# A change to a kernel

A Trainium2 kernel in raw Bass. Each change is traced through the code before it is run; then its result is given, and at the end why.

## The inputs

From the reference program:

~~~python
kernel_name = 'mk_adj_resnorm_d1_adj_r2_788ee5'
_drawn_inputs = setup_inputs
def setup_inputs(seed: int=0):
    np.random.seed(seed)
    _w = jnp.asarray
    def _rec_inputs():
        import jax
        import jax.numpy as jnp
        _gk = jax.random.key(seed)
        x = -0.0002422 + 1 * jax.random.normal(jax.random.fold_in(_gk, 1), (32, 256, 512), jnp.float32)
        _a = jax.random.bernoulli(jax.random.fold_in(_gk, 2), 0.0625, (32, 256, 256))
        adj = _a.astype(jnp.int32)
        return (x, adj)
    x, adj = _rec_inputs()
    def _L0_gnn_setup():
        import jax, jax.numpy as jnp
        import numpy as np
        IN_DIM = 512
        OUT_DIM = 512
        BATCH = 128
        NUM_OBJS = 100
        key = jax.random.key(seed)
        k1, k2, k3, k4, k5 = jax.random.split(key, 5)
        stdv = 1.0 / np.sqrt(OUT_DIM)
        feature = jax.random.normal(k1, (BATCH, NUM_OBJS, IN_DIM), dtype=jnp.float32)
        graph = jax.random.randint(k2, (BATCH, NUM_OBJS, NUM_OBJS), 0, 2, dtype=jnp.int32)
        weight = jax.random.uniform(k3, (IN_DIM, OUT_DIM), dtype=jnp.float32, minval=-stdv, maxval=stdv)
        wq = jax.random.uniform(k4, (IN_DIM, OUT_DIM), dtype=jnp.float32, minval=-stdv, maxval=stdv)
        wk = jax.random.uniform(k5, (IN_DIM, OUT_DIM), dtype=jnp.float32, minval=-stdv, maxval=stdv)
        return {'feature': feature, 'graph': graph, 'weight': weight, 'wq': wq, 'wk': wk}
    _L0_gnn_all = _L0_gnn_setup()
    _L0_gnn_in = {k: v for k, v in _L0_gnn_all.items() if k in ('weight', 'wq', 'wk')}
    del _L0_gnn_all
    return {'x': x, 'adj': adj, 'L0_gnn_weight': _L0_gnn_in['weight'], 'L0_gnn_wq': _L0_gnn_in['wq'], 'L0_gnn_wk': _L0_gnn_in['wk']}
def setup_inputs(seed=0):
    import zlib
    import numpy as np
    out = dict(_drawn_inputs(seed))
    spreads = {}
    factors = {}
    for name, (base, spread) in spreads.items():
        noise = np.random.default_rng([zlib.crc32(name.encode()), seed]).standard_normal(out[name].shape)
        drawn = base * np.exp(spread * noise) if base else spread * noise
        out[name] = jnp.asarray(drawn.astype(out[name].dtype))
    for name, factor in factors.items():
        out[name] = (out[name] * factor).astype(out[name].dtype)
    return out
~~~

## The kernel

This version passes the check below. Parts that the changes do not touch are left out, as marked.

~~~python
from contextlib import ExitStack
import concourse.bass as bass
from concourse import mybir
ALU = mybir.AluOpType
ACT = mybir.ActivationFunctionType
F32 = mybir.dt.float32
F32R = mybir.dt.float32r
I32 = mybir.dt.int32
P = 128
EPS = 1e-5
P1, P7, P6, P5, P2, P3, P4 = range(7)
HALVES = 14
DONE = {(P2, 0): 1, (P1, 0): 2, (P1, 1): 3, (P7, 0): 4, (P6, 0): 5, (P6, 1): 6, (P7, 1): 7, (P5, 0): 8,
        (P5, 1): 9, (P2, 1): 10, (P3, 0): 11, (P3, 1): 12, (P4, 0): 13, (P4, 1): 14}
COPIES = 6
SUMS = 3
A11, A12, A21, A22 = range(4)
A_ORDER = (A11, A21, A12, A22)
S1, S2, S3, S4 = range(4)
S_ORDER = (S3, S2, S1, S4)
B11, B12, B21, B22, T1, T2, T3, D4 = range(8)
W_ORDER = (T1, T3, T2, D4)
G_PLACE = {B11: 0, B21: 1, B22: 2, T1: 3, T2: 4, T3: 5, D4: 6}
def gnn_resnorm(nc: bass.Bass, x, x_t, adj_t, w, wq_t, wk_t, out):
    B, N, D = x.shape
    PAIRS = B // 2
    K = D // P
    M = N // P
    R = 2 * M
    assert D == 512 and 2 * N == 512 and PAIRS % 2 == 0 and PAIRS >= 4 and K == R
# ... lines 31 to 35 left out
    with ExitStack() as ctx:
        def sb(name, shape, dt=F32):
            return ctx.enter_context(nc.sbuf_tensor(name, shape, dt))
        def bank(name):
            return ctx.enter_context(nc.psum_tensor(name, [P, 2, N], F32))
        def sem(name):
            return ctx.enter_context(nc.semaphore(name))
# ... lines 43 to 52 left out
        xn = sb("xn", [P, 2, R, D])
# ... lines 54 to 57 left out
        v_hi = sb("v_hi", [P, R, 2, N], F32R)
        v_lo = sb("v_lo", [P, R, 2, N], F32R)
        soft = sb("soft", [P, R, N])
        p_hi = sb("p_hi", [P, R, N], F32R)
        p_lo = sb("p_lo", [P, R, N], F32R)
        squares = sb("squares", [P, D])
        g_hi = sb("g_hi", [P, 7, 2, N], F32R)
        g_lo = sb("g_lo", [P, 7, 2, N], F32R)
        w_hi = sb("w_hi", [P, 8, 2, N], F32R)
        w_lo = sb("w_lo", [P, 8, 2, N], F32R)
        neg_mean = sb("neg_mean", [P, R])
        square_sum = sb("square_sum", [P, R])
        var_eps = sb("var_eps", [P, R])
        rstd = sb("rstd", [P, R])
        minus_half = sb("minus_half", [P, R])
        c1, c2, c3, c22, c11, c21 = (parts[:, i] for i in range(6))
        w_raw, wq_raw = xn[:, 1], xn[:, 0]
        wk_raw = parts[:, 0:4].rearrange("q k j n -> q k (j n)")
        wq_hi, wq_lo = t_hi, t_lo
        wk_hi, wk_lo = a_hi[:, 1], a_lo[:, 1]
        def raw_block(raw, b):
            h, j = b // 2, b % 2
            return raw[:, 2 * h:2 * h + 2, j * N:(j + 1) * N]
        b12 = parts[:, 0]
        def quarter(x, k):
            return x[:, k // 2::2, k % 2]
        def g_sum(b):
            return xn[:, 0, b - T1].rearrange("q (j n) -> q j n", j=2)
        def w_sum(b):
            return raw_block(w_raw, {T1: B11, T2: B22, T3: B12, D4: B21}[b])
        chain = ctx.enter_context(nc.psum_tensor("chain", [P, 2, 2, N], F32))
        bank_y, bank_z = bank("bank_y"), bank("bank_z")
        chain_t, chain_v = chain[:, :, 0], chain[:, :, 1]
        ring = [chain[:, 0], chain[:, 1], bank_y[:], bank_z[:]]
        o_bank = [bank(f"o_bank{i}") for i in range(4)]
        s_bank, g_bank = o_bank[:2], o_bank
        x0_loaded = [sem(f"x0_loaded{k}") for k in range(4)]
        w_loaded = [sem(f"w_loaded{k}") for k in range(K)]
        wq_loaded = [sem(f"wq_loaded{k}") for k in range(K)]
        wk_loaded = [sem(f"wk_loaded{k}") for k in range(K)]
        xt_loaded, zeros_ready = sem("xt_loaded"), sem("zeros_ready")
        xn_loaded = [sem(f"xn_loaded{s}") for s in range(2)]
        adj_loaded = [sem(f"adj_loaded{s}") for s in range(2)]
        y_stored = [sem(f"y_stored{s}") for s in range(2)]
        w0_hi_ready, w_hi_ready, w_lo_ready = sem("w0_hi_ready"), sem("w_hi_ready"), sem("w_lo_ready")
        wt_summed, wt_hi_ready, wt_lo_ready = sem("wt_summed"), sem("wt_hi_ready"), sem("wt_lo_ready")
        qk_hi_ready, qk_lo_ready = sem("qk_hi_ready"), sem("qk_lo_ready")
        g_filled, g_hi_ready, g_lo_ready = sem("g_filled"), sem("g_hi_ready"), sem("g_lo_ready")
        b12_copied = sem("b12_copied")
        gt_summed, gt_hi_ready, gt_lo_ready = sem("gt_summed"), sem("gt_hi_ready"), sem("gt_lo_ready")
        a_hi_ready, a_lo_ready = sem("a_hi_ready"), sem("a_lo_ready")
        x_summed, s_hi_ready, s_lo_ready = sem("x_summed"), sem("s_hi_ready"), sem("s_lo_ready")
        filled, copied, summed = sem("filled"), sem("copied"), sem("summed")
        t0_filled, t_hi_ready, t_lo_ready = sem("t0_filled"), sem("t_hi_ready"), sem("t_lo_ready")
        v0_filled, v_hi_ready, v_lo_ready = sem("v0_filled"), sem("v_hi_ready"), sem("v_lo_ready")
        s_filled, o_filled = sem("s_filled"), sem("o_filled")
        masked, max_ready, exp_ready = sem("masked"), sem("max_ready"), sem("exp_ready")
        inv_ready, p_hi_ready, p_lo_ready = sem("inv_ready"), sem("p_hi_ready"), sem("p_lo_ready")
        added, mean_ready, squared = sem("added"), sem("mean_ready"), sem("squared")
        half_ready, var_ready, rstd_ready, normed = (
            sem("half_ready"), sem("var_ready"), sem("rstd_ready"), sem("normed"))
        def t_matrix(p):
            return 2 * p - 2
        def v_matrix(p):
            return 2 * p - 1
        block = ctx.enter_context(nc.Block())
        @block.sync
        def _(sp):
            def load_xt(p, second=False):
                if not second:
                    sp.wait_ge(x_summed, 4 * p - 4)
                sp.wait_ge(a_lo_ready, 4 * p)
                sp.dma_start(xt[:], x_t[p].rearrange("q (u k n) -> q u k n", u=4, k=2)).then_inc(xt_loaded, 16)
            def load_adj(p, slot):
                sp.dma_start(adj[:, slot], adj_t[p].rearrange("q (r n) -> q r n", r=R)).then_inc(adj_loaded[slot], 16)
            def load_xn(p, slot):
                sp.dma_start(xn[:, slot], x_rows[p]).then_inc(xn_loaded[slot], 16)
            def step(p, slot, stored, more=2):
                if more >= 2:
                    load_xt(p + 2)
                    sp.wait_ge(masked, 2 * p + 2)
                    load_adj(p + 2, slot)
                sp.wait_ge(normed, R * p)
                sp.dma_start(out_rows[p - 1], xn[:, 1 - slot]).then_inc(y_stored[1 - slot], 16)
                if more >= 1:
                    sp.wait_ge(y_stored[1 - slot], 16 * stored)
                    load_xn(p + 1, 1 - slot)
            x0 = x_t[0].rearrange("q (u k n) -> q u k n", u=4, k=2)
            for k in range(K):
                sp.dma_start(quarter(xt, k), quarter(x0, k)).then_inc(x0_loaded[k], 16)
                sp.dma_start(w_raw[:, k], w_rows[:, k]).then_inc(w_loaded[k], 16)
            for k in range(K):
                sp.dma_start(wq_raw[:, k], wq_rows[:, k]).then_inc(wq_loaded[k], 16)
                sp.dma_start(wk_raw[:, k], wk_rows[:, k]).then_inc(wk_loaded[k], 16)
            load_xt(1, second=True)
            load_adj(0, 0)
            load_adj(1, 1)
            sp.wait_ge(gt_lo_ready, 4)
            load_xn(0, 0)
            load_xt(2)
            sp.wait_ge(wt_lo_ready, 4)
            load_xn(1, 1)
            sp.wait_ge(masked, 2)
            load_adj(2, 0)
            step(1, 1, 1)
            step(2, 0, 1)
            with sp.Fori(1, PAIRS // 2 - 2) as i:
                step(2 * i + 1, 1, i + 1)
                step(2 * i + 2, 0, i + 1)
            step(PAIRS - 3, 1, PAIRS // 2 - 1)
            step(PAIRS - 2, 0, PAIRS // 2 - 1, more=1)
            step(PAIRS - 1, 1, PAIRS // 2, more=0)
            for r in range(R):
                sp.wait_ge(normed, R * (PAIRS - 1) + r + 1)
                sp.dma_start(out_rows[PAIRS - 1][:, r], xn[:, 1, r]).then_inc(y_stored[1], 16)
            sp.wait_ge(y_stored[0], 16 * (PAIRS // 2))
            sp.wait_ge(y_stored[1], 16 * (PAIRS // 2 - 1 + R))
        @block.tensor
        def _(pe):
            def add_chunk(dst, a, b, first, last, shared=False):
                nc.tensor.matmul(dst, a[0], b[0], start=first, stop=False, skip_group_check=shared)
                nc.tensor.matmul(dst, a[0], b[1], start=False, stop=False, skip_group_check=shared)
                return nc.tensor.matmul(dst, a[1], b[0], start=False, stop=last, skip_group_check=shared)
            LEFT = {P1: A11, P2: A12, P4: A22, P6: S2, P5: S1, P7: S3, P3: S4}
            RIGHT = {P1: B11, P2: B21, P4: D4, P6: T2, P5: T1, P7: T3, P3: B22}
            def opens(i, c):
                return i in (P1, P2) or (i, c) == (P7, 0)
            def closes(i):
                return i in (P2, P3, P4)
            def left_parts(i, slot):
                u = LEFT[i]
                if i in (P1, P2, P4):
                    return a_hi[:, slot, u], a_lo[:, slot, u]
                return s_hi[:, u], s_lo[:, u]
            def t_half(i, c, slot, to):
                xh, xl = left_parts(i, slot)
                b, cols = G_PLACE[RIGHT[i]], slice(c * P, (c + 1) * P)
                for k in range(2):
                    last = add_chunk(to[:, c], (g_hi[:, b, k, cols], g_lo[:, b, k, cols]),
                                     (xh[:, k], xl[:, k]), k == 0 and opens(i, c), k == 1 and closes(i), i != P2)
                last.then_inc(filled, 1)
            def v_half(i, c, slot, to):
                xh, xl = left_parts(i, slot)
                b, rows = RIGHT[i], slice(c * P, (c + 1) * P)
                for k in range(2):
                    last = add_chunk(to[:, c], (xh[:, k, rows], xl[:, k, rows]),
                                     (w_hi[:, b, k], w_lo[:, b, k]), k == 0 and opens(i, c), k == 1 and closes(i), i != P2)
                last.then_inc(filled, 1)
            def copy_taken(m, n):
                pe.wait_ge(copied, COPIES * m + n)
            def sum_taken(m, n):
                pe.wait_ge(summed, SUMS * m + n)
            def x_split(p, n):
                pe.wait_ge(a_lo_ready, 4 * p + n)
            def xs_split(p, n):
                pe.wait_ge(s_lo_ready, 4 * p - 4 + n)
            def fill_t(p, slot, first=False):
                m = t_matrix(p)
                if first:
                    pe.wait_ge(gt_lo_ready, 4)
                else:
                    sum_taken(m - 1, 2)
                x_split(p, 3)
                t_half(P2, 0, slot, bank_z)
                if not first:
                    pe.wait_ge(v_lo_ready, 4 * p - 2)
                t_half(P1, 0, slot, chain_t)
                t_half(P1, 1, slot, chain_t)
                if not first:
                    sum_taken(m - 1, 3)
                xs_split(p, 1)
                t_half(P7, 0, slot, bank_y)
                copy_taken(m, 1)
                xs_split(p, 2)
                t_half(P6, 0, slot, chain_t)
                copy_taken(m, 2)
                t_half(P6, 1, slot, chain_t)
                t_half(P7, 1, slot, bank_y)
                copy_taken(m, 3)
                xs_split(p, 3)
                t_half(P5, 0, slot, chain_t)
                copy_taken(m, 4)
                t_half(P5, 1, slot, chain_t)
                t_half(P2, 1, slot, bank_z)
                copy_taken(m, 5)
                xs_split(p, 4)
                t_half(P3, 0, slot, chain_t)
                copy_taken(m, 6)
                t_half(P3, 1, slot, chain_t)
                sum_taken(m, 1)
                x_split(p, 4)
                t_half(P4, 0, slot, bank_y)
                t_half(P4, 1, slot, bank_y)
# ... lines 251 to 275 left out
            def v0_parts(r, k):
                a, rows = (r // M) * 2 + k // 2, slice(r % M * P, (r % M + 1) * P)
                b, kk = k // 2 * 2, k % 2
                return ((a_hi[:, 0, a, kk, rows], a_lo[:, 0, a, kk, rows]),
                        (w_hi[:, b:b + 2, kk], w_lo[:, b:b + 2, kk]))
# ... lines 281 to 298 left out
            def fill_last_of_first_v():
                pe.wait_ge(gt_summed, 8)
                for k in range(K):
                    left, right = v0_parts(R - 1, k)
                    last = add_chunk(o_bank[3][:], left, right, k == 0, k == K - 1)
                last.then_inc(v0_filled, 1)
            def g_chunk(j, k):
                half, cols = j // 2, slice(j % 2 * P, (j % 2 + 1) * P)
                return add_chunk(g_bank[j][:], (wq_hi[:, k, half, cols], wq_lo[:, k, half, cols]),
                                 (wk_hi[:, k], wk_lo[:, k]), k == 0, k == K - 1)
            def fill_g():
                for k in range(K):
                    pe.wait_ge(qk_lo_ready, 2 * k + 2)
                    for j in range(2):
                        last = g_chunk(j, k)
                        if k == K - 1:
                            last.then_inc(g_filled, 1)
                for j in range(2, K):
                    for k in range(K):
                        last = g_chunk(j, k)
                    last.then_inc(g_filled, 1)
            def g_parts(k, j):
                kk, cols = k % 2, slice(j % 2 * P, (j % 2 + 1) * P)
                if k < 2 and j >= 2:
                    return p_hi[:, kk, cols], p_lo[:, kk, cols]
                b = G_PLACE[k // 2 * 2 + j // 2]
                return g_hi[:, b, kk, cols], g_lo[:, b, kk, cols]
            def fill_first_t():
                for k in range(K):
                    pe.wait_ge(g_lo_ready, (2, 4, 5, 6)[k])
                    h, kk = k // 2, k % 2
                    for j in range(K):
                        if k == 0 and j < R - 1:
                            pe.wait_ge(v_lo_ready, j + 1)
                        last = add_chunk(ring[j], g_parts(k, j), (a_hi[:, 0, h::2, kk], a_lo[:, 0, h::2, kk]),
                                         k == 0, k == K - 1)
                        if k == K - 1:
                            last.then_inc(t0_filled, 1)
            def fill_s(p, slot, first=False):
                for g in range(2):
                    pe.wait_ge(t_lo_ready, 4 if first else 4 * p + 3 + g)
                    if not first:
                        pe.wait_ge(added, R * p - R + g + 1)
                    for m in range(M):
                        rows = slice(m * P, (m + 1) * P)
                        for k in range(K):
                            u = 2 * g + k // 2
                            last = add_chunk(s_bank[g][:, m],
                                             (a_hi[:, slot, u, k % 2, rows], a_lo[:, slot, u, k % 2, rows]),
                                             (t_hi[:, u, k % 2], t_lo[:, u, k % 2]), k == 0, k == K - 1)
                    last.then_inc(s_filled, 1)
            def fill_o(p, first=False, last=False):
                for g in range(2):
                    pe.wait_ge(p_lo_ready, R * p + M * g + M)
                    if first:
                        pe.wait_ge(v_lo_ready, 4)
                    else:
                        pe.wait_ge(v_lo_ready, R * p + (2 if last and g == 0 else 3 + g))
                    for n in range(M):
                        rows = slice(n * P, (n + 1) * P)
                        for m in range(M):
                            t = g * M + m
                            last = add_chunk(o_bank[g * M + n][:], (p_hi[:, t, rows], p_lo[:, t, rows]),
                                             (v_hi[:, t], v_lo[:, t]), m == 0, m == M - 1)
                        last.then_inc(o_filled, 1)
            def step(p, slot, first=False):
                fill_t(p, slot, first)
                fill_o(p - 1, first)
                fill_s(p, slot)
                fill_v(p, slot, first)
            pe.wait_ge(zeros_ready, 1)
            for _ in range(7):
                nc.tensor.matmul(o_bank[1][:], s_hi[:, 0, 0, 0:P], s_hi[:, 0], start=True, stop=True)
            fill_first_v()
            fill_g()
            fill_first_t()
            fill_last_of_first_v()
            fill_s(0, 0, first=True)
            step(1, 1, first=True)
            step(2, 0)
            with pe.Fori(1, PAIRS // 2 - 1) as i:
                step(2 * i + 1, 1)
                step(2 * i + 2, 0)
            step(PAIRS - 1, 1)
            fill_o(PAIRS - 1, last=True)
        @block.scalar
        def _(act):
            def split_a(p, slot, k):
                if k == 0:
                    act.wait_ge(xt_loaded, 16 * p)
                a = A_ORDER[k]
                nc.scalar.copy(a_hi[:, slot, a], xt[:, a]).then_inc(a_hi_ready, 1)
            def split_s(p, s, first=False):
                act.wait_ge(x_summed, 4 * p - 4 + s + 1)
                if not first:
                    used_by = {S3: P7, S2: P6, S1: P5, S4: P3}[s]
                    act.wait_ge(filled, HALVES * v_matrix(p - 1) + DONE[used_by, 1])
                nc.scalar.copy(s_hi[:, s], xs[:, s]).then_inc(s_hi_ready, 1)
            def copy_part(m, i, c, src, dst, reader, first=False):
                if not first:
                    act.wait_ge(summed, SUMS * (m - 1) + reader)
                act.wait_ge(filled, HALVES * m + DONE[i, c])
                nc.scalar.copy(dst[:, c], src[:, c]).then_inc(copied, 1)
            def copy_p1(m, src, first=False):
                copy_part(m, P1, 0, src, c1, 2, first)
                copy_part(m, P1, 1, src, c1, 2, first)
            def copy_p6(m, src, first=False):
                copy_part(m, P6, 0, src, c2, 3, first)
                copy_part(m, P6, 1, src, c2, 3, first)
            def copy_p5(m, src, first=False):
                copy_part(m, P5, 0, src, c3, 1, first)
                copy_part(m, P5, 1, src, c3, 1, first)
            def split_t(p, u):
                m = t_matrix(p)
                if u == A12:
                    act.wait_ge(filled, HALVES * m + DONE[P3, 1])
                    whole = chain_t
                else:
                    act.wait_ge(summed, SUMS * m + {A22: 1, A11: 2, A21: 3}[u])
                    whole = {A22: c22, A11: c11, A21: c21}[u]
                nc.scalar.copy(t_hi[:, u], whole).then_inc(t_hi_ready, 1)
            def split_v(p, u):
                m = v_matrix(p)
                if u == A12:
                    act.wait_ge(filled, HALVES * m + DONE[P3, 1])
                    whole = chain_v
                else:
                    act.wait_ge(summed, SUMS * m + {A22: 1, A11: 2, A21: 3}[u])
                    whole = {A22: c22, A11: c11, A21: c21}[u]
                g, j = u // 2, u % 2
                nc.scalar.copy(v_hi[:, M * g:M * g + M, j], whole).then_inc(v_hi_ready, 1)
            def exponent(p, r):
                act.wait_ge(max_ready, R * p + r + 1)
                nc.scalar.activation(soft[:, r], soft[:, r], ACT.Exp, bias=neg_max[:, r:r + 1],
                                     scale=-1.0, accum_out=exp_sum[:, r:r + 1]).then_inc(exp_ready, 1)
            def split_p(p, r):
                if r == 0:
                    act.wait_ge(inv_ready, p + 1)
                nc.scalar.activation(p_hi[:, r], soft[:, r], ACT.Copy,
                                     scale=inv_sum[:, r:r + 1]).then_inc(p_hi_ready, 1)
            def centred_squares(p, slot, r, by_tile=False):
                if by_tile:
                    act.wait_ge(mean_ready, p + 1 + r)
                elif r == 0:
                    act.wait_ge(mean_ready, p + 1)
                if by_tile or r > 0:
                    act.wait_ge(squared, R * p + r)
                nc.scalar.activation(squares[:], xn[:, slot, r], ACT.Square, bias=neg_mean[:, r:r + 1],
                                     accum_out=square_sum[:, r:r + 1]).then_inc(squared, 1)
            def step(p, slot, more=True, first=False):
                m = t_matrix(p)
                copy_p1(m, chain_t, first)
                split_p(p - 1, 0)
                copy_p6(m, chain_t, first)
                split_p(p - 1, 1)
                copy_p5(m, chain_t, first)
                split_p(p - 1, 2)
                act.wait_ge(s_filled, 2 * p)
                split_t(p, A22)
                split_p(p - 1, 3)
                split_t(p, A11)
                split_t(p, A12)
                if more:
                    split_a(p + 1, 1 - slot, 0)
                split_t(p, A21)
                if more:
                    for k in range(1, 4):
                        split_a(p + 1, 1 - slot, k)
                for r in range(R):
                    centred_squares(p - 1, 1 - slot, r)
                exponent(p, 0)
                exponent(p, 1)
                m = v_matrix(p)
                copy_p1(m, chain_v)
                exponent(p, 2)
                copy_p6(m, chain_v)
                exponent(p, 3)
                copy_p5(m, chain_v)
                if more:
                    split_s(p + 1, S3)
                    split_s(p + 1, S2)
                else:
                    split_p(p, 0)
                    split_p(p, 1)
                act.wait_ge(o_filled, R * p)
                if more:
                    split_v(p, A22)
                    split_s(p + 1, S1)
                    split_v(p, A12)
                    split_v(p, A11)
                    split_s(p + 1, S4)
                    split_v(p, A21)
                else:
                    split_v(p, A12)
                    split_v(p, A11)
                    split_p(p, 2)
                    split_v(p, A22)
                    split_p(p, 3)
                    split_v(p, A21)
            def split_first_v(r):
                act.wait_ge(v0_filled, r + 1)
                nc.scalar.copy(v_hi[:, r], ring[r] if r < R - 1 else o_bank[3][:]).then_inc(v_hi_ready, 1)
            def split_g(j):
                act.wait_ge(g_filled, j + 1)
                if j < 2:
                    nc.scalar.mul(g_hi[:, G_PLACE[B11], j], g_bank[j][:, 0], -1.0).then_inc(g_hi_ready, 1)
                    nc.scalar.mul(p_hi[:, j], g_bank[j][:, 1], -1.0).then_inc(g_hi_ready, 1)
                    if j == 0:
                        act.wait_ge(qk_lo_ready, 2 * K)
                    nc.scalar.mul(b12[:, j], g_bank[j][:, 1], -1.0).then_inc(b12_copied, 1)
                else:
                    b = G_PLACE[B21]
                    nc.scalar.mul(g_hi[:, b:b + 2, j - 2], g_bank[j][:], -1.0).then_inc(g_hi_ready, 1)
            def split_gt(b):
                act.wait_ge(gt_summed, 2 * (b - T1) + 2)
                nc.scalar.copy(g_hi[:, G_PLACE[b]], g_sum(b)).then_inc(gt_hi_ready, 1)
            def split_wt(b):
                act.wait_ge(wt_summed, W_ORDER.index(b) + 1)
                nc.scalar.copy(w_hi[:, b], w_sum(b)).then_inc(wt_hi_ready, 1)
            def split_first_t(j):
                act.wait_ge(t0_filled, j + 1)
                nc.scalar.copy(t_hi[:, j // 2::2, j % 2], ring[j]).then_inc(t_hi_ready, 1)
            for k in range(K):
                act.wait_ge(x0_loaded[k], 16)
                nc.scalar.copy(quarter(a_hi[:, 0], k), quarter(xt, k)).then_inc(a_hi_ready, 1)
                if k > 0:
                    act.wait_ge(w_loaded[k], 16)
                    b = k // 2 * 2
                    nc.scalar.copy(w_hi[:, b:b + 2, k % 2],
                                   w_raw[:, k].rearrange("q (j n) -> q j n", j=2)).then_inc(w_hi_ready, 1)
            for k in range(K):
                act.wait_ge(wq_loaded[k], 16)
                act.wait_ge(wk_loaded[k], 16)
                nc.scalar.copy(wq_hi[:, k], wq_raw[:, k].rearrange("q (j n) -> q j n", j=2)).then_inc(qk_hi_ready, 1)
                nc.scalar.copy(wk_hi[:, k], wk_raw[:, k].rearrange("q (j n) -> q j n", j=2)).then_inc(qk_hi_ready, 1)
# ... lines 534 to 550 left out
            for r in range(R):
                exponent(0, r)
            act.wait_ge(gt_summed, 8)
            step(1, 1, first=True)
            step(2, 0)
            with act.Fori(1, PAIRS // 2 - 1) as i:
                step(2 * i + 1, 1)
                step(2 * i + 2, 0)
            step(PAIRS - 1, 1, more=False)
            for r in range(R):
                centred_squares(PAIRS - 1, 1, r, by_tile=True)
        @block.vector
        def _(dve):
            def rest(dst, whole, hi):
                return nc.vector.tensor_tensor(dst, whole, hi.bitcast(F32), ALU.subtract)
            def sum_c22(m):
                dve.wait_ge(copied, COPIES * m + 6)
                dve.wait_ge(filled, HALVES * m + DONE[P7, 1])
                nc.vector.tensor_tensor(c22, c3, bank_y[:], ALU.add).then_inc(summed, 1)
            def sum_c11(m):
                dve.wait_ge(copied, COPIES * m + 2)
                dve.wait_ge(filled, HALVES * m + DONE[P2, 1])
                nc.vector.tensor_tensor(c11, c1, bank_z[:], ALU.add).then_inc(summed, 1)
            def sum_c21(m):
                dve.wait_ge(copied, COPIES * m + 4)
                dve.wait_ge(filled, HALVES * m + DONE[P4, 1])
                nc.vector.tensor_tensor(c21, c2, bank_y[:], ALU.add).then_inc(summed, 1)
            T_AT, V_AT = {A22: 1, A11: 2, A12: 3, A21: 4}, {A22: 1, A12: 2, A11: 3, A21: 4}
            V_LAST = {A12: 1, A11: 2, A22: 3, A21: 4}
            def split_t(p, u):
                dve.wait_ge(t_hi_ready, 4 * p + T_AT[u])
                whole = {A22: c22, A11: c11, A12: chain_t, A21: c21}[u]
                rest(t_lo[:, u], whole, t_hi[:, u]).then_inc(t_lo_ready, 1)
            def split_v(p, u, at=V_AT):
                dve.wait_ge(v_hi_ready, 4 * p + at[u])
                whole = {A22: c22, A11: c11, A12: chain_v, A21: c21}[u]
                rows, j = slice(u // 2 * M, u // 2 * M + M), u % 2
                rest(v_lo[:, rows, j], whole, v_hi[:, rows, j]).then_inc(v_lo_ready, 1)
            def mask(p, slot, turn, g):
                if g == 0:
                    dve.wait_ge(adj_loaded[slot], 16 * turn + 16)
                dve.wait_ge(s_filled, 2 * p + g + 1)
                nc.vector.scalar_tensor_tensor(
                    out=soft[:, g * M:(g + 1) * M], in0=adj[:, slot, g * M:(g + 1) * M], scalar=0.0,
                    in1=s_bank[g][:], op0=ALU.not_equal, op1=ALU.mult).then_inc(masked, 1)
            def relu_max(p, r):
                dve.wait_ge(masked, 2 * p + r // M + 1)
                nc.vector.tensor_scalar(soft[:, r], soft[:, r], 0.0, None, ALU.min, ALU.min,
                                        accum_out=neg_max[:, r:r + 1]).then_inc(max_ready, 1)
            def invert(p):
                dve.wait_ge(exp_ready, R * p + R)
                nc.vector.reciprocal(inv_sum[:], exp_sum[:]).then_inc(inv_ready, 1)
            def split_p(p, r):
                if r == 0:
                    dve.wait_ge(inv_ready, p + 1)
                dve.wait_ge(p_hi_ready, R * p + r + 1)
                nc.vector.scalar_tensor_tensor(
                    out=p_lo[:, r], in0=soft[:, r], scalar=inv_sum[:, r:r + 1],
                    in1=p_hi[:, r].bitcast(F32), op0=ALU.mult, op1=ALU.subtract).then_inc(p_lo_ready, 1)
            def residual(p, slot, turn, r):
                if r == 0:
                    dve.wait_ge(xn_loaded[slot], 16 * turn + 16)
                dve.wait_ge(o_filled, R * p + r + 1)
                nc.vector.scalar_tensor_tensor(
                    out=xn[:, slot, r], in0=o_bank[r][:].rearrange("q j n -> q (j n)"), scalar=1.0,
                    in1=xn[:, slot, r], op0=ALU.mult, op1=ALU.add,
                    accum_out=y_sum[:, r:r + 1]).then_inc(added, 1)
            def means(p):
                dve.wait_ge(added, R * p + R)
                nc.vector.tensor_scalar_mul(neg_mean[:], y_sum[:], -1.0 / D).then_inc(mean_ready, 1)
            def variances(p):
                dve.wait_ge(squared, R * p + R)
                nc.vector.tensor_scalar(var_eps[:], square_sum[:], 1.0 / D, EPS, ALU.mult,
                                        ALU.add).then_inc(var_ready, 1)
            def normalise(p, slot, r):
                if r == 0:
                    dve.wait_ge(rstd_ready, p + 1)
                nc.vector.tensor_scalar(xn[:, slot, r], xn[:, slot, r], neg_mean[:, r:r + 1], rstd[:, r:r + 1],
                                        ALU.add, ALU.mult).then_inc(normed, 1)
            def step(p, slot, turn, more=True):
                before = turn if slot == 1 else turn - 1
                m = t_matrix(p)
                split_p(p - 1, 0)
                split_p(p - 1, 1)
                sum_c22(m)
                split_p(p - 1, 2)
                dve.wait_ge(v_lo_ready, 4 * p)
                sum_c11(m)
                split_t(p, A22)
                split_p(p - 1, 3)
                split_t(p, A11)
                split_t(p, A12)
                residual(p - 1, 1 - slot, before, 0)
                sum_c21(m)
                residual(p - 1, 1 - slot, before, 1)
                split_t(p, A21)
                residual(p - 1, 1 - slot, before, 2)
                residual(p - 1, 1 - slot, before, 3)
                means(p - 1)
                mask(p, slot, turn, 0)
                relu_max(p, 0)
                relu_max(p, 1)
                variances(p - 1)
                mask(p, slot, turn, 1)
                relu_max(p, 2)
                relu_max(p, 3)
                for r in range(R):
                    normalise(p - 1, 1 - slot, r)
                m = v_matrix(p)
                invert(p)
                sum_c22(m)
                sum_c11(m)
                if more:
                    split_v(p, A22)
                    split_v(p, A12)
                    sum_c21(m)
                    split_v(p, A11)
                    split_v(p, A21)
                else:
                    split_p(p, 0)
                    split_p(p, 1)
                    split_v(p, A12, V_LAST)
                    split_v(p, A11, V_LAST)
                    sum_c21(m)
                    split_p(p, 2)
                    split_v(p, A22, V_LAST)
                    split_p(p, 3)
                    split_v(p, A21, V_LAST)
            def split_first_v(r):
                dve.wait_ge(v_hi_ready, r + 1)
                rest(v_lo[:, r], ring[r] if r < R - 1 else o_bank[3][:], v_hi[:, r]).then_inc(v_lo_ready, 1)
            def split_g(j):
                def rest_of(dst, rows, hi):
                    nc.vector.scalar_tensor_tensor(out=dst, in0=rows, scalar=-1.0, in1=hi.bitcast(F32), op0=ALU.mult,
                                                   op1=ALU.subtract).then_inc(g_lo_ready, 1)
                dve.wait_ge(g_hi_ready, (2, 4, 5, 6)[j])
                if j < 2:
# ... lines 688 to 694 left out
            def sum_gt(b, k):
                dst = g_sum(b)[:, k]
                if b == T1:
                    dve.wait_ge(b12_copied, k + 1)
                    nc.vector.tensor_tensor(dst, g_bank[k][:, 0], b12[:, k], ALU.add).then_inc(gt_summed, 1)
                else:
                    if b != T3:
                        dve.wait_ge(gt_summed, (1 if b == T2 else 3) + k)
                    block, less = {T2: (1, g_sum(T1)), T3: (1, b12), D4: (0, g_sum(T2))}[b]
                    nc.vector.scalar_tensor_tensor(out=dst, in0=g_bank[2 + k][:, block], scalar=-1.0, in1=less[:, k],
                                                   op0=ALU.mult, op1=ALU.subtract).then_inc(gt_summed, 1)
            def split_gt(b):
                dve.wait_ge(gt_hi_ready, b - T1 + 1)
                rest(g_lo[:, G_PLACE[b]], g_sum(b), g_hi[:, G_PLACE[b]]).then_inc(gt_lo_ready, 1)
            def split_first_t(j):
                dve.wait_ge(t_hi_ready, j + 1)
                rest(t_lo[:, j // 2::2, j % 2], ring[j], t_hi[:, j // 2::2, j % 2]).then_inc(t_lo_ready, 1)
            nc.vector.memset(s_hi[:, 0].bitcast(F32), 0.0).then_inc(zeros_ready, 1)
            dve.wait_ge(w_loaded[0], 16)
            nc.vector.tensor_copy(w_hi[:, 0:2, 0], w_raw[:, 0].rearrange("q (j n) -> q j n", j=2)).then_inc(w0_hi_ready, 1)
# ... lines 715 to 758 left out
            def mean_of(r):
                dve.wait_ge(added, R * (PAIRS - 1) + r + 1)
                nc.vector.tensor_scalar_mul(neg_mean[:, r:r + 1], y_sum[:, r:r + 1],
                                            -1.0 / D).then_inc(mean_ready, 1)
            def variance_of(r):
                dve.wait_ge(squared, R * (PAIRS - 1) + r + 1)
                nc.vector.tensor_scalar(var_eps[:, r:r + 1], square_sum[:, r:r + 1], 1.0 / D, EPS, ALU.mult,
                                        ALU.add).then_inc(var_ready, 1)
            def normalise_last(r):
                dve.wait_ge(rstd_ready, PAIRS + r)
                nc.vector.tensor_scalar(xn[:, 1, r], xn[:, 1, r], neg_mean[:, r:r + 1], rstd[:, r:r + 1],
                                        ALU.add, ALU.mult).then_inc(normed, 1)
            for r in range(R):
                residual(PAIRS - 1, 1, PAIRS // 2 - 1, r)
                mean_of(r)
                if r >= 1:
                    variance_of(r - 1)
                if r >= 2:
                    normalise_last(r - 2)
            variance_of(R - 1)
            normalise_last(R - 2)
            normalise_last(R - 1)
        @block.gpsimd
        def _(pool):
            def sum_x(p, first=False):
                pool.wait_ge(xt_loaded, 16 * p)
                if not first:
                    pool.wait_ge(s_lo_ready, 4 * p - 4)
                nc.gpsimd.tensor_tensor(xs[:, S1], xt[:, A21], xt[:, A22], ALU.add).then_inc(x_summed, 1)
                pool.wait_ge(x_summed, 4 * p - 3)
                nc.gpsimd.tensor_tensor(xs[:, S2], xs[:, S1], xt[:, A11], ALU.subtract).then_inc(x_summed, 1)
                nc.gpsimd.tensor_tensor(xs[:, S3], xt[:, A11], xt[:, A21], ALU.subtract).then_inc(x_summed, 1)
                pool.wait_ge(x_summed, 4 * p - 2)
                nc.gpsimd.tensor_tensor(xs[:, S4], xt[:, A12], xs[:, S2], ALU.subtract).then_inc(x_summed, 1)
            def split_a(p, slot):
                for k, a in enumerate(A_ORDER):
                    pool.wait_ge(a_hi_ready, 4 * p + k + 1)
                    nc.gpsimd.tensor_tensor(a_lo[:, slot, a], xt[:, a], a_hi[:, slot, a].bitcast(F32),
                                            ALU.subtract).then_inc(a_lo_ready, 1)
            def split_s(p):
                for k, s in enumerate(S_ORDER):
                    pool.wait_ge(s_hi_ready, 4 * p - 4 + k + 1)
                    nc.gpsimd.tensor_tensor(s_lo[:, s], xs[:, s], s_hi[:, s].bitcast(F32),
                                            ALU.subtract).then_inc(s_lo_ready, 1)
            def reciprocal_root(p):
                pool.wait_ge(var_ready, p + 1)
                nc.gpsimd.tensor_tensor(rstd[:], var_eps[:], minus_half[:], ALU.pow).then_inc(rstd_ready, 1)
            def step(p, slot):
                sum_x(p + 1)
                split_a(p + 1, 1 - slot)
                reciprocal_root(p - 1)
                split_s(p + 1)
            nc.gpsimd.memset(minus_half[:], -0.5).then_inc(half_ready, 1)
            pool.wait_ge(half_ready, 1)
            pool.wait_ge(qk_lo_ready, 2 * K)
            sum_x(1, first=True)
            split_a(1, 1)
            split_s(1)
            nc.gpsimd.tensor_tensor(w_sum(T1), raw_block(w_raw, B12), raw_block(w_raw, B11),
                                    ALU.subtract).then_inc(wt_summed, 1)
            pool.wait_ge(wt_summed, 1)
            nc.gpsimd.tensor_tensor(w_sum(T3), raw_block(w_raw, B22), raw_block(w_raw, B12),
                                    ALU.subtract).then_inc(wt_summed, 1)
            nc.gpsimd.tensor_tensor(w_sum(T2), raw_block(w_raw, B22), w_sum(T1), ALU.subtract).then_inc(wt_summed, 1)
            pool.wait_ge(wt_summed, 3)
            nc.gpsimd.tensor_tensor(w_sum(D4), raw_block(w_raw, B21), w_sum(T2), ALU.subtract).then_inc(wt_summed, 1)
            for k, b in enumerate(W_ORDER):
                pool.wait_ge(wt_hi_ready, k + 1)
                nc.gpsimd.tensor_tensor(w_lo[:, b], w_sum(b), w_hi[:, b].bitcast(F32),
                                        ALU.subtract).then_inc(wt_lo_ready, 1)
            step(1, 1)
            step(2, 0)
            with pool.Fori(1, PAIRS // 2 - 1) as i:
                step(2 * i + 1, 1)
                step(2 * i + 2, 0)
            reciprocal_root(PAIRS - 2)
            for r in range(R):
                pool.wait_ge(var_ready, PAIRS + r)
                nc.gpsimd.tensor_tensor(rstd[:, r:r + 1], var_eps[:, r:r + 1], minus_half[:, r:r + 1],
                                        ALU.pow).then_inc(rstd_ready, 1)
def kernel(x, adj, L0_gnn_weight, L0_gnn_wq, L0_gnn_wk):
    import numpy as np
    from concourse import bacc
    from concourse.bass_utils import run_bass_kernel_spmd
    x, adj = np.asarray(x), np.asarray(adj)
    B, N, D = x.shape
    arrays = {
        "x": np.ascontiguousarray(x),
        "x_t": np.ascontiguousarray(
            x.reshape(B // 2, 2, N, 2, 2, P).transpose(0, 5, 1, 3, 4, 2)).reshape(B // 2, P, -1),
        "adj_t": np.ascontiguousarray(
            adj.reshape(B // 2, 2, N, N // P, P).transpose(0, 4, 1, 3, 2)).reshape(B // 2, P, -1),
        "w": np.ascontiguousarray(L0_gnn_weight),
        "wq_t": np.ascontiguousarray(np.asarray(L0_gnn_wq).T),
        "wk_t": np.ascontiguousarray(np.asarray(L0_gnn_wk).T),
    }
    nc = bacc.Bacc("TRN2", target_bir_lowering=False, num_devices=1)
    args = [nc.dram_tensor(f"in_{name}", a.shape, mybir.dt.from_np(a.dtype), kind="ExternalInput").ap()
            for name, a in arrays.items()]
    out = nc.dram_tensor("out", x.shape, F32, kind="ExternalOutput").ap()
    gnn_resnorm(nc, *args, out)
    r = run_bass_kernel_spmd(nc, [{f"in_{name}": a for name, a in arrays.items()}], core_ids=[0])
    return r.results[0]["out"]
~~~

## The check

Each version is built for the chip and then run in the instruction-level simulator with its race detector on. The run must end, and the outputs must be finite and agree with the reference within bounds. A version can fail by a data race, a semaphore race, a deadlock, NaN or inf, wrong values, a read of memory that it has not written, or a refusal by the build. The simulator fills memory that was never written with NaN and refuses most reads of bytes that still belong to an earlier tile.

## Change 1, to the kernel above

~~~diff
--- before.py
+++ after.py
@@ -18,6 +18,7 @@
 A_ORDER = (A11, A21, A12, A22)
 S1, S2, S3, S4 = range(4)
 S_ORDER = (S3, S2, S1, S4)
+V_LAST = {A22: 1, A11: 2, A12: 3, A21: 4}
 B11, B12, B21, B22, T1, T2, T3, D4 = range(8)
 W_ORDER = (T1, T3, T2, D4)
 G_PLACE = {B11: 0, B21: 1, B22: 2, T1: 3, T2: 4, T3: 5, D4: 6}
@@ -70,6 +71,8 @@
         var_eps = sb("var_eps", [P, R])
         rstd = sb("rstd", [P, R])
         minus_half = sb("minus_half", [P, R])
+        half_stats = sb("half_stats", [P, 2, 6])
+        row_stats = sb("row_stats", [P, 2])
         c1, c2, c3, c22, c11, c21 = (parts[:, i] for i in range(6))
         w_raw, wq_raw = xn[:, 1], xn[:, 0]
         wk_raw = parts[:, 0:4].rearrange("q k j n -> q k (j n)")
@@ -110,9 +113,10 @@
         filled, copied, summed = sem("filled"), sem("copied"), sem("summed")
         t0_filled, t_hi_ready, t_lo_ready = sem("t0_filled"), sem("t_hi_ready"), sem("t_lo_ready")
         v0_filled, v_hi_ready, v_lo_ready = sem("v0_filled"), sem("v_hi_ready"), sem("v_lo_ready")
-        s_filled, o_filled = sem("s_filled"), sem("o_filled")
+        s_filled, o_filled, half_filled = sem("s_filled"), sem("o_filled"), sem("half_filled")
         masked, max_ready, exp_ready = sem("masked"), sem("max_ready"), sem("exp_ready")
         inv_ready, p_hi_ready, p_lo_ready = sem("inv_ready"), sem("p_hi_ready"), sem("p_lo_ready")
+        half_added, half_added_stats, row_aggregated = sem("half_added"), sem("half_added_stats"), sem("row_aggregated")
         added, mean_ready, squared = sem("added"), sem("mean_ready"), sem("squared")
         half_ready, var_ready, rstd_ready, normed = (
             sem("half_ready"), sem("var_ready"), sem("rstd_ready"), sem("normed"))
@@ -347,13 +351,13 @@
                                              (a_hi[:, slot, u, k % 2, rows], a_lo[:, slot, u, k % 2, rows]),
                                              (t_hi[:, u, k % 2], t_lo[:, u, k % 2]), k == 0, k == K - 1)
                     last.then_inc(s_filled, 1)
-            def fill_o(p, first=False, last=False):
+            def fill_o(p, first=False):
                 for g in range(2):
                     pe.wait_ge(p_lo_ready, R * p + M * g + M)
                     if first:
                         pe.wait_ge(v_lo_ready, 4)
                     else:
-                        pe.wait_ge(v_lo_ready, R * p + (2 if last and g == 0 else 3 + g))
+                        pe.wait_ge(v_lo_ready, R * p + 3 + g)
                     for n in range(M):
                         rows = slice(n * P, (n + 1) * P)
                         for m in range(M):
@@ -361,6 +365,23 @@
                             last = add_chunk(o_bank[g * M + n][:], (p_hi[:, t, rows], p_lo[:, t, rows]),
                                              (v_hi[:, t], v_lo[:, t]), m == 0, m == M - 1)
                         last.then_inc(o_filled, 1)
+            def fill_last_o():
+                p = PAIRS - 1
+                for u in (A11, A22, A12, A21):
+                    g, j = u // 2, u % 2
+                    pe.wait_ge(p_lo_ready, R * p + M * g + M)
+                    pe.wait_ge(v_lo_ready, R * p + V_LAST[u])
+                    for n in range(M):
+                        rows = slice(n * P, (n + 1) * P)
+                        for m in range(M):
+                            t = g * M + m
+                            last = add_chunk(o_bank[g * M + n][:, j],
+                                             (p_hi[:, t, rows], p_lo[:, t, rows]),
+                                             (v_hi[:, t, j], v_lo[:, t, j]), m == 0, m == M - 1, True)
+                        if u in (A12, A21):
+                            last.then_inc(o_filled, 1)
+                        elif (u, n) == (A22, M - 1):
+                            last.then_inc(half_filled, 1)
             def step(p, slot, first=False):
                 fill_t(p, slot, first)
                 fill_o(p - 1, first)
@@ -380,7 +401,7 @@
                 step(2 * i + 1, 1)
                 step(2 * i + 2, 0)
             step(PAIRS - 1, 1)
-            fill_o(PAIRS - 1, last=True)
+            fill_last_o()
         @block.scalar
         def _(act):
             def split_a(p, slot, k):
@@ -480,6 +501,8 @@
                 else:
                     split_p(p, 0)
                     split_p(p, 1)
+                    split_p(p, 2)
+                    split_p(p, 3)
                 act.wait_ge(o_filled, R * p)
                 if more:
                     split_v(p, A22)
@@ -489,11 +512,9 @@
                     split_s(p + 1, S4)
                     split_v(p, A21)
                 else:
+                    split_v(p, A22)
+                    split_v(p, A11)
                     split_v(p, A12)
-                    split_v(p, A11)
-                    split_p(p, 2)
-                    split_v(p, A22)
-                    split_p(p, 3)
                     split_v(p, A21)
             def split_first_v(r):
                 act.wait_ge(v0_filled, r + 1)
@@ -557,7 +578,7 @@
                 step(2 * i + 1, 1)
                 step(2 * i + 2, 0)
             step(PAIRS - 1, 1, more=False)
-            for r in range(R):
+            for r in range(R - 1):
                 centred_squares(PAIRS - 1, 1, r, by_tile=True)
         @block.vector
         def _(dve):
@@ -576,7 +597,6 @@
                 dve.wait_ge(filled, HALVES * m + DONE[P4, 1])
                 nc.vector.tensor_tensor(c21, c2, bank_y[:], ALU.add).then_inc(summed, 1)
             T_AT, V_AT = {A22: 1, A11: 2, A12: 3, A21: 4}, {A22: 1, A12: 2, A11: 3, A21: 4}
-            V_LAST = {A12: 1, A11: 2, A22: 3, A21: 4}
             def split_t(p, u):
                 dve.wait_ge(t_hi_ready, 4 * p + T_AT[u])
                 whole = {A22: c22, A11: c11, A12: chain_t, A21: c21}[u]
@@ -667,14 +687,12 @@
                     split_v(p, A11)
                     split_v(p, A21)
                 else:
-                    split_p(p, 0)
-                    split_p(p, 1)
+                    for r in range(R):
+                        split_p(p, r)
+                    split_v(p, A22, V_LAST)
+                    split_v(p, A11, V_LAST)
                     split_v(p, A12, V_LAST)
-                    split_v(p, A11, V_LAST)
                     sum_c21(m)
-                    split_p(p, 2)
-                    split_v(p, A22, V_LAST)
-                    split_p(p, 3)
                     split_v(p, A21, V_LAST)
             def split_first_v(r):
                 dve.wait_ge(v_hi_ready, r + 1)
@@ -768,16 +786,34 @@
                 dve.wait_ge(rstd_ready, PAIRS + r)
                 nc.vector.tensor_scalar(xn[:, 1, r], xn[:, 1, r], neg_mean[:, r:r + 1], rstd[:, r:r + 1],
                                         ALU.add, ALU.mult).then_inc(normed, 1)
-            for r in range(R):
-                residual(PAIRS - 1, 1, PAIRS // 2 - 1, r)
+            def last_half(j, first):
+                row, cols = xn[:, 1, R - 1], slice(j * N, (j + 1) * N)
+                if first:
+                    dve.wait_ge(half_filled, 1)
+                else:
+                    dve.wait_ge(o_filled, R * PAIRS)
+                nc.vector.tensor_tensor(row[:, cols], o_bank[R - 1][:, j], row[:, cols], ALU.add).then_inc(half_added, 1)
+                dve.wait_ge(half_added, 1 if first else 2)
+                nc.vector.bn_stats(half_stats[:, j], row[:, cols]).then_inc(half_added_stats, 1)
+            last = PAIRS - 1
+            dve.wait_ge(xn_loaded[1], 16 * (PAIRS // 2))
+            last_half(1, True)
+            for r in range(R - 1):
+                residual(last, 1, PAIRS // 2 - 1, r)
                 mean_of(r)
                 if r >= 1:
                     variance_of(r - 1)
-                if r >= 2:
-                    normalise_last(r - 2)
-            variance_of(R - 1)
-            normalise_last(R - 2)
-            normalise_last(R - 1)
+            last_half(0, False)
+            dve.wait_ge(half_added_stats, 2)
+            nc.vector.bn_aggr(row_stats[:], half_stats[:]).then_inc(row_aggregated, 1)
+            dve.wait_ge(row_aggregated, 1)
+            nc.vector.tensor_scalar(var_eps[:, R - 1:R], row_stats[:, 1:2], EPS, None, ALU.add).then_inc(var_ready, 1)
+            variance_of(R - 2)
+            for r in range(R - 1):
+                normalise_last(r)
+            dve.wait_ge(rstd_ready, PAIRS + R - 1)
+            nc.vector.tensor_scalar(xn[:, 1, R - 1], xn[:, 1, R - 1], row_stats[:, 0:1], rstd[:, R - 1:R],
+                                    ALU.subtract, ALU.mult).then_inc(normed, 1)
         @block.gpsimd
         def _(pool):
             def sum_x(p, first=False):
~~~

### Trace

1. Hunks, in order.
 - `V_LAST` moves to module level as `{A22: 1, A11: 2, A12: 3, A21: 4}`.
 - New SBUF `half_stats [P,2,6]` and `row_stats [P,2]`.
 - New semaphores `half_filled`, `half_added`, `half_added_stats`, `row_aggregated`.
 - `fill_o` loses `last`; `fill_last_o` fills half banks in the order A11, A22, A12, A21 and increments `half_filled` and `o_filled`.
 - ScalarE's last step issues four `split_p`, then `split_v` in the order A22, A11, A12, A21; its tail runs `centred_squares` for three rows only.
 - VectorE's last step is reordered to match.
 - VectorE's tail adds `last_half`, `bn_stats` and `bn_aggr` for row 3, and reorders `var_ready` and `normed`. GpSimd is untouched.

2. Does moving `split_p(p, 2)` and `split_p(p, 3)` ahead of `act.wait_ge(o_filled, R * p)` overwrite `p_hi` while TensorE still reads it for pair p-1? ScalarE first meets `act.wait_ge(inv_ready, p + 1)`. `invert(p)` follows all four `residual(p - 1, ...)` on VectorE, and the last of those waits `o_filled` at `R*(p-1)+4`. That count means `fill_o(p-1)` has finished. VectorE's `p_lo` writes follow the same wait, so the move is ordered.

3. Can the new last-step order deadlock? VectorE runs `invert`, `sum_c22`, `sum_c11`, four `split_p`, then `split_v` A22, A11, A12, then `sum_c21`, then A21. ScalarE's A22 needs `summed` 1 and A11 needs 2, both already issued. A12 needs `filled` at P3's second half, and A21 needs `summed` 3, which VectorE issues after its A12. `v_hi_ready` values 4p+1 to 4p+4 match `V_LAST`. No cycle appears in the printed lines; `fill_v` itself is left out.

4. `fill_last_o` counts with R=4, M=2, PAIRS=16, p=15. A11 waits `p_lo_ready` 62 and `v_lo_ready` 62; A22 waits 64 and 61; A12 waits 62 and 63; A21 waits 64 and 64. `half_filled` reaches 1 after bank 3's right half. A12 raises `o_filled` to 61 and 62, A21 to 63 and 64. Residual r waits 61+r, and bank r is then complete in both halves. These counts agree.

5. Do two halves of one bank disturb each other's sums? Each half runs `m == 0` with start and then `m == 1` to its end before the other half starts. The Trainium skill's PSUM page says a first matmul clears written bits over the bank, not data. A finished half therefore keeps its value, and no group is open across another's start.

6. Is VectorE's early read of bank 3 ordered against TensorE? `last_half(1, True)` waits `half_filled` 1 and reads `o_bank[3][:, 1]`. TensorE later writes `o_bank[3][:, 0]` for A21, gated by `v_lo_ready` 64. VectorE issues that increment, from `split_v(p, A21, V_LAST)`, before the bank read. Nothing makes TensorE wait for `half_added`, so the two accesses to bank 3 are unordered. The columns are disjoint, but the PSUM page names a TensorE write beside a VectorE read of one bank and quadrant as a collision. About six matmuls (A21, n=0) lie between the gate and the bank 3 write, so actual overlap is a matter of timing. This is a possible conflict.

7. Row 3's own chain. `half_added` 1 and 2 gate the two `bn_stats`, `half_added_stats` 2 gates `bn_aggr`, and `row_aggregated` 1 gates the read of `row_stats`. Both `half_stats` slots are written before aggregation, and `xn_loaded[1]` is waited at 16*8 before the first half. Column 1 serves as variance and column 0 as mean, the mean being subtracted at the end. Every read here has a prior write and a wait.

8. ScalarE's three tail rows: `mean_ready` reaches 15 before the tail, and `mean_of(r)` lifts it to 16+r, the value `centred_squares` waits for. `squared` runs from 60 to 63, and `variance_of(r)` waits 61+r, so r=2 is the last. The dropped fourth row is matched by VectorE no longer calling `variance_of(3)`.

9. `var_ready` by hand. Fifteen increments come from `variances(0)` to `variances(14)`. The tail loop issues `variance_of(0)` at r=1, giving 16, and `variance_of(1)` at r=2, giving 17. Next comes row 3: `nc.vector.tensor_scalar(var_eps[:, R - 1:R], ...).then_inc(var_ready, 1)`, giving 18. Only after it comes `variance_of(R - 2)`, giving 19.

10. What does GpSimd expect? Its unchanged loop is `pool.wait_ge(var_ready, PAIRS + r)` followed by a read of `var_eps[:, r:r + 1]`. For r=0 and r=1 the waits are 16 and 17 and the rows match. For r=2 the wait is 18, which row 3's increment meets, yet the instruction reads `var_eps[:, 2:3]`. `variance_of(2)` writes that column only with the 19th increment. For r=3 the wait is 19 and the row was already written.

11. Could another wait order the r=2 read after that write? GpSimd's only wait there is on `var_ready`. VectorE's `variance_of(2)` waits `squared` 63 from ScalarE and never waits for GpSimd's third root. The write of `var_eps[:, 2]` and its read are therefore unordered on every schedule. At 18 GpSimd may read the previous pair's variance from `variances(14)`, a finite stale value, so `rstd[:, 2]` can also come out wrong.

12. Does `normalise_last` shield the result? It waits `rstd_ready` at `PAIRS + r`, which only shows that GpSimd wrote `rstd[:, r]`, not that its input was fresh. The final store waits on `normed` in row order 0 to 3, which still matches the new order.

13. Ranking. The mismatch on `var_eps[:, 2]` is structural: row 3 publishes under the count that GpSimd takes for row 2, and nothing orders the read with the later write. The bank 3 overlap is a second unordered pair, met earlier if the detector works by bank. Both are races. Stale, wrong numbers in row 2 of the last pair would be the consequence, but the race detector should speak first. The forecast is a data race.

Verdict before the run: it fails with a data race (chance of passing: 3 in 100).

### Result

The version failed with a data race.

~~~text
PsumBankConflict: PSUM bank conflict (core 0): DVE READ(o_bank3) and the earlier PE WRITE(o_bank3) both use PSUM bank 7, partitions 0-31, and nothing orders them: the earlier instruction is PE instruction #3842 and engine DVE is only synchronized with PE instructions through #3823.
Prior Instruction I-1994 :  PE Matmult out=[dt.float32@o_bank3_set:[[512, 128], [1, 256]]] in=[dt.float32r@v_hi_set+1024:[[2048, 128], [1, 256]], dt.float32r@p_hi_set+640:[[1024, 128], [1, 128]]] start_tensor_calc=True stop_tensor_calc=False tile_size=(128, 128) tile_position=(0, 0) 
Current Instruction I-3375 : DVE TensorTensor wait:S[half_filled]>=1 out=[dt.float32@xn_set+3840:[[4096, 128], [1, 256]]] in=[dt.float32@o_bank3_set+256:[[512, 128], [1, 256]], dt.float32@xn_set+3840:[[4096, 128], [1, 256]]] op=AluOpType.add  update:S[half_added]++1
~~~

## Trying a fix

Step 6 found it: PE #3842, I-1994, starts A21 in `o_bank3`, and I-3375's read waits only on `half_filled`. TensorE must wait for `half_added` 1 before that bank. Steps 9 to 11 found a second fault: row 2 must raise `var_ready` before row 3.

~~~diff
--- before.py
+++ after.py
@@ -373,4 +373,6 @@
                     pe.wait_ge(v_lo_ready, R * p + V_LAST[u])
                     for n in range(M):
+                        if (u, n) == (A21, M - 1):
+                            pe.wait_ge(half_added, 1)
                         rows = slice(n * P, (n + 1) * P)
                         for m in range(M):
@@ -808,6 +810,6 @@
             nc.vector.bn_aggr(row_stats[:], half_stats[:]).then_inc(row_aggregated, 1)
             dve.wait_ge(row_aggregated, 1)
+            variance_of(R - 2)
             nc.vector.tensor_scalar(var_eps[:, R - 1:R], row_stats[:, 1:2], EPS, None, ALU.add).then_inc(var_ready, 1)
-            variance_of(R - 2)
             for r in range(R - 1):
                 normalise_last(r)
~~~

The first `half_added` follows VectorE's read of bank 3 and needs only `half_filled`, raised after A22, so the new wait closes the conflict without a cycle. `var_ready` 18 and 19 now mean rows 2 and 3, as GpSimd expects. The second `half_added` comes after `o_filled` 64, hence after the new wait. The remaining risk is the untested `bn_stats` and `bn_aggr` path, which looks small. Chance of passing: 88 in 100.

The patched version passed the check.

The pass confirms the two edits together and the `bn_stats` and `bn_aggr` path; the patched version was not run on a chip. The patch cures the bank fault and gives up the overlap of A21's n=1 group with VectorE's read. The `var_ready` swap, tested by no run alone, gives up row 3's earlier count. The forecast's "needs only `half_filled`" is wrong: `xn_loaded[1]` is waited first.

## Why change 1 failed

The rule goes by bank and 32-partition quadrant, so disjoint columns do not help. In the passing kernel `residual` waited `o_filled` at `R * p + r + 1`, after every write to its bank. The Trainium skill's PSUM page says that a TensorE write overlapping a VectorE read of one bank and quadrant raises an error and mostly spoils the read. A run on a chip can be harmed; whether the two overlap there is timing, not run.

The trace in hindsight. The forecast of a data race was right. Step 6 holds the reported pair, with the right halves, gate and six intervening matmuls, and the result settles its doubt: the detector counts disjoint columns of one bank as a conflict. Step 13 ranked that pair second, although the missing order is just as fixed in the code.

The count in steps 9 to 11 holds by hand. The first run stopped before that fault could show, and the patched version removes it, so its outcome was never run. Step 3 left `fill_v` unseen.

To carry over. When a change lets one engine touch part of a PSUM bank early, check that no other engine's access to the same bank and 32-partition quadrant is unordered with it, disjoint columns or not.
